# A change to a kernel

A Trainium2 kernel in raw Bass for eight cores. Each change is traced through the code before it is run; then its result is given, and at the end why.

## The inputs

From the reference program:

~~~python
kernel_name = 'mk_seq_preln_d1_jaxref_1024_a85a97'
def setup_inputs(seed: int = 0):
    np.random.seed(seed)
    _w = jnp.asarray
    def _L0_attn_setup():
        import jax, jax.numpy as jnp
        import numpy as np
        DIM = 1024
        NUM_HEADS = 16
        HEAD_DIM = DIM // NUM_HEADS
        SCALE = HEAD_DIM ** (-0.5)
        key = jax.random.key(seed)
        k1, k2, k3 = jax.random.split(key, 3)
        x = jax.random.normal(k1, (4, 2048, DIM), dtype=jnp.float32)
        w_qkv = jax.random.normal(k2, (DIM, 3 * DIM), dtype=jnp.float32) * DIM ** (-0.5)
        b_qkv = jnp.zeros((3 * DIM,), dtype=jnp.float32)
        w_proj = jax.random.normal(k3, (DIM, DIM), dtype=jnp.float32) * DIM ** (-0.5)
        b_proj = jnp.zeros((DIM,), dtype=jnp.float32)
        return {'x': x, 'w_qkv': w_qkv, 'b_qkv': b_qkv, 'w_proj': w_proj, 'b_proj': b_proj}
    _L0_attn_in = _L0_attn_setup()
    def _L0_ffn_setup():
        import jax, jax.numpy as jnp
        import numpy as np
        MANT_BITS = 8
        _PWL_X = jnp.linspace(-4.0, 4.0, 33, dtype=jnp.float32)
        _PWL_Y = 0.5 * _PWL_X * (1.0 + jax.lax.erf(_PWL_X / jnp.sqrt(jnp.float32(2.0))))
        def float2fix(x, mantissa_bits):
            s = jnp.float32(2.0 ** mantissa_bits)
            q = jnp.round(x * s) / s
            return x + jax.lax.stop_gradient(q - x)
        def pwlin_gelu_basic(x, mantissa_bits_in, mantissa_bits_out):
            xq = float2fix(x, mantissa_bits_in)
            y = jnp.interp(xq, _PWL_X, _PWL_Y)
            y = jnp.where(xq > 4.0, xq, jnp.where(xq < -4.0, jnp.float32(0.0), y))
            return float2fix(y, mantissa_bits_out)
        key = jax.random.key(seed)
        k_x, k_w1, k_b1, k_w2, k_b2 = jax.random.split(key, 5)
        dim, ff_dim = (1024, 4096)
        B, S = (32, 512)
        sc1 = 1.0 / np.sqrt(dim)
        sc2 = 1.0 / np.sqrt(ff_dim)
        return {'x': jax.random.normal(k_x, (B, S, dim), dtype=jnp.float32), 'w1': jax.random.uniform(k_w1, (dim, ff_dim), jnp.float32, -sc1, sc1), 'b1': jax.random.uniform(k_b1, (ff_dim,), jnp.float32, -sc1, sc1), 'w2': jax.random.uniform(k_w2, (ff_dim, dim), jnp.float32, -sc2, sc2), 'b2': jax.random.uniform(k_b2, (dim,), jnp.float32, -sc2, sc2)}
    _L0_ffn_in = _L0_ffn_setup()
    _d = {
        "L0_attn_x": _L0_attn_in["x"],
        "L0_attn_w_qkv": _L0_attn_in["w_qkv"],
        "L0_attn_b_qkv": _L0_attn_in["b_qkv"],
        "L0_attn_w_proj": _L0_attn_in["w_proj"],
        "L0_attn_b_proj": _L0_attn_in["b_proj"],
        "L0_ffn_w1": _L0_ffn_in["w1"],
        "L0_ffn_b1": _L0_ffn_in["b1"],
        "L0_ffn_w2": _L0_ffn_in["w2"],
        "L0_ffn_b2": _L0_ffn_in["b2"],
    }
    _x0 = _d["L0_attn_x"]
    _d["L0_attn_x"] = jax.random.normal(jax.random.fold_in(jax.random.key(seed), 1), (16, 2048, 1024), dtype=_x0.dtype)
    del _x0
    return _d
~~~

## The kernel

This version passes the check below. Parts that the changes do not touch are left out, as marked.

~~~python
import contextlib
import numpy as np
import concourse.bass as bass
import concourse.mybir as mybir
from concourse.bass_utils import run_bass_kernel_spmd
F32 = mybir.dt.float32
BF16 = mybir.dt.bfloat16
I32 = mybir.dt.int32
I16 = mybir.dt.int16
AF = mybir.ActivationFunctionType
ALU = mybir.AluOpType
AX = mybir.AxisListType
NSEQ = 2
S = 2048
D = 1024
FF = 4096
NDC = 8
NTT = 16
NPAIR = 8
NG = NSEQ * NPAIR
QB = 256
NQB = S // QB
NKT = S // 128
TB = 512
NB = NSEQ * S // TB
NHM = FF // 128
NHP = NHM // 2
# ... lines 28 to 33 stand in the diff
GUARD = 60.0
class Slots:
    def __init__(self, slots):
        self.free = [(k, None) for k in slots]
    def take(self):
        return self.free.pop(0)
    def give(self, k, user):
        self.free.append((k, user))
class Lane:
    def __init__(self, lo, hi, tasks):
        self.lo, self.hi = lo, hi
        self.tasks = [gen for gen, _ in tasks]
        self.units = sum(n for _, n in tasks)
        self.done = 0
    def step(self, t):
        if t < self.lo:
            return
        if t + 1 >= self.hi:
            yield from self.pump(1 << 30)
        else:
            yield from self.pump(-(-self.units * (t + 1 - self.lo) // (self.hi - self.lo)) - self.done)
    def pump(self, n):
        while n > 0 and self.tasks:
            try:
                got = next(self.tasks[0])
                n -= 1
                self.done += 1
                yield from got
            except StopIteration as e:
                if e.value:
                    yield from e.value
                self.tasks.pop(0)
class Plan:
    def __init__(self):
        self.index = {}
        self.count = {}
        self.bank = {}
        self.bank_prev = {}
        self.slot = {}
# ... lines 73 to 85 stand in the diff
        self.count[kind] = self.count.get(kind, 0) + 1
# ... lines 87 to 93 stand in the diff
        self.later.setdefault(self.clock + dt, []).extend(items)
    def tick(self):
        out = self.later.pop(self.clock, [])
        self.clock += 1
        done = []
        for item in out:
# ... lines 100 to 106 stand in the diff
            return [item] + [("w1load", i) for i in range(5)]
        return [item]
    def load_x(self, unit, ring):
# ... lines 110 to 113 left out
    def transposes(self, unit):
        self.open_bank(unit, self.fbank)
        self.close_bank(unit, self.fbank)
        return unit
    def qk_tile(self, g, which, tb):
        unit = ("qk", g, which, tb)
        self.open_bank(unit, self.fbank)
        for dc in range(NDC - 1):
            yield [("qkm", unit, dc)]
        self.close_bank(unit, self.fbank)
        yield [("qkm", unit, NDC - 1), unit]
    def qk_task(self, g):
        for which in (1, 0):
            for tb in range(4):
                for items in self.qk_tile(g, which, tb):
# ... lines 129 to 137 stand in the diff
    def v_task(self, s, nb, tts):
        for tt in tts:
            unit = ("v", s, nb, tt)
            self.open_bank(unit, self.fbank)
            for dc in range(NDC - 1):
                yield [("vm", unit, dc)]
            self.close_bank(unit, self.fbank)
            items = [("vm", unit, NDC - 1), unit]
# ... lines 146 to 152 left out
        for tt in range(8):
# ... lines 154 to 177 left out
        for item in (("gn", 0, 1), ("gn", 0, 0), ("gd", 0)):
# ... lines 179 to 182 left out
    def ln1_task(self):
        late = None
        for gi in range(4):
            tts = range(4 * gi, 4 * gi + 4)
            yield [self.load_x(("xb", tt), self.xring) for tt in tts]
            for tt in tts:
                yield [("stat1", tt)]
            yield [("rstd1", gi)]
            for tt in tts:
# ... lines 192 to 201 stand in the diff
        for tt in range(3):
            yield [("pl", s, tt)]
        for tt in range(n):
            yield self.proj_load(s, tt, self.xring)
    def proj_rows(self, s, tt):
        items = [self.transposes(("trp", s, tt))]
        return items + [("pl", s, tt + 3)] if tt + 3 < NTT else items
    def proj_task(self, s, ahead, banks):
        yield self.proj_rows(s, 0)
        for tt in range(NTT):
            if tt + 1 < NTT:
                yield self.proj_rows(s, tt + 1)
            for nb in range(2):
                unit = ("proj", s, tt, nb)
                self.open_bank(unit, banks)
                for dc in range(NDC - 1):
                    yield [("projm", unit, dc)]
                self.close_bank(unit, banks)
                items = [("projm", unit, NDC - 1), unit]
                if nb == 1:
                    items.append(("x1", s, tt))
                    self.number(f"xs{self.slot[('xp', s, tt)]}", ("x1", s, tt))
                    self.xring.give(self.slot[("xp", s, tt)], ("x1", s, tt))
                    if tt + ahead < NTT:
                        items += self.proj_load(s, tt + ahead, self.xring)
                yield items
    def ln2_task(self, b, ring):
        s, tb = divmod(b, 4)
        first = [("rstd2", b)]
        late = None
        for i in range(5):
            if i < 4:
# ... lines 234 to 293 stand in the diff
        for items in self.proj_ahead(1, 2):
            yield from items
    def w1_unit(self, k):
        b, hp = divmod(k, NHP)
        for h in range(2):
            for dc in range(NDC - 1):
                yield [("w1m", k, h, dc)]
            yield [("w1m", k, h, NDC - 1), ("w1", k, h)]
    def w2_half(self, b, h):
        j, half = divmod(h, 2)
        tt, nb = divmod(j, 2)
        unit = ("w2", b, tt, nb)
        first = []
# ... lines 307 to 310 left out
        for i in range(15):
            yield first + [("w2m", unit, 16 * half + i)]
            first = []
        items = [("w2m", unit, 16 * half + 15)]
# ... lines 315 to 323 left out
        self.lanes = []
# ... lines 325 to 328 left out
    def ffn_step(self, k):
        b, hp = divmod(k, NHP)
        hh = k - NHP - 1
        pre, fill, post = [], [], []
# ... lines 333 to 346 left out
        for lane in self.lanes:
            pre += lane.step(k)
        n = 0
        while gens:
            left = []
            for gen in gens:
                items = next(gen, None)
# ... lines 354 to 371 left out
    def wait_ge(self, sem, v):
        if v > self.passed.get(sem.name, 0):
            self.passed[sem.name] = v
            self.e.wait_ge(sem, v)
# ... lines 376 to 383 left out
def build():
    nc = bass.Bass("TRN2", target_bir_lowering=False, dynamic_dma_scratch_size=16384)
    plan = Plan()
# ... lines 387 to 404 left out
    es = contextlib.ExitStack()
    with es:
        def sb(name, shape, dt, st=None):
            return (st or es).enter_context(nc.sbuf_tensor(name, shape, dt))
        sem = {name: es.enter_context(nc.semaphore(name)) for name in SEMS}
        identb = sb("identb", [128, 128], BF16)
        ones32 = sb("ones32", [128, 32], BF16)
        onesq = sb("onesq", [128, 128], BF16)
        bqt = sb("bqt", [128, 16], F32)
        b1t = sb("b1t", [128, 32], F32)
        c025 = sb("c025", [128, 1], F32)
        gb = sb("gb", [128, NG], F32)
        gm = sb("gm", [128, 4], F32)
        gmb = sb("gmb", [128, 2], BF16)
# ... lines 419 to 424 left out
        xntm = sb("xntm", [128, 2, 1024], BF16)
        ceps = sb("ceps", [128, 1], F32)
        esX = contextlib.ExitStack()
# ... lines 428 to 436 stand in the diff
        wv = sb("wv", [128, NDC, 512], BF16, esA)
        vt0 = sb("vt0", [128, NTT, 8 * 65], BF16, esA)
        bvbc = sb("bvbc", [128, 1024], F32, esA)
        sq = sb("sq", [128, 4, 512], BF16, esA)
        stg = sb("stg", [128, 2, NDC, 128], BF16, esA)
# ... lines 442 to 451 stand in the diff
        wpj = sb("wpj", [128, NDC, D], BF16, esA)
        xmore = sb("xmore", [128, 1024], F32, esA)
        vt = [vt0, vt1]
        esA.close()
        esB = contextlib.ExitStack()
        w1s = sb("w1s", [128, 5, NDC, 128], BF16, esB)
        w2b = sb("w2b", [128, NHM, D], BF16, esB)
        n16 = sb("n16", [128, 3, 1024], I16, esB)
        nf = sb("nf", [128, 2, 1024], I16, esB)
        g0 = sb("g0", [128, 2, 1024], F32, esB)
        g1 = sb("g1", [128, 2, 1024], F32, esB)
        gbuf0 = sb("gbuf0", [128, NHM, TB], BF16, esB)
        gbuf1 = sb("gbuf1", [128, NHM, TB], BF16, esB)
        t32 = sb("t32", [128, 2, 512], I32, esB)
        b2bc = sb("b2bc", [128, 1024], F32, esB)
        gbuf = [gbuf0, gbuf1]
        esB.close()
        xslot = [xin[:, i, :] for i in range(3)] + [xmore[:]] + [xext[:, i, :] for i in range(4)]
        NROW = {"xa": 0, "xb": 16}
        def evacuated(unit):
            kind = unit[0]
            if kind == "tr0":
                return sem["tr0_a"], ix[unit] + 1
            if kind == "qk" and unit[1] == 0:
                return sem["qk_a"], ix[unit] + 1
            if kind == "qk":
                return sem["qk_v"], ix[unit] + 1 - 8
            return sem[{"tr1": "tr1_v", "tr2": "tr2_v", "trp": "trp_v", "v": "v_v", "gn": "gm_v", "gd": "gg_v", "proj": "proj_v",
                        "w2": "t32_v"}[kind]], ix[unit] + 1
# ... lines 481 to 498 left out
        N_EXP = NG * PAIR
        PV0_END = 12 * PAIR
        def tensor(engine):
            e = Once(engine)
            def bank_free(unit):
# ... lines 504 to 510 stand in the diff
                for c in range(NDC):
                    ins = engine.transpose(pt[:, c * 128:(c + 1) * 128], src[:, c * 128:(c + 1) * 128], identb[:])
                ins.then_inc(signal, 1)
            def qk_matmul(unit, dc):
                _, g, which, tb = unit
                s = g // NPAIR
                if dc == 0:
                    e.wait_ge(sem[f"wqk{g % 2}"], 32 * (g // 2 + 1))
                    if s == 0:
                        e.wait_ge(sem["tr0_a"], 4 * tb + 4)
# ... lines 521 to 527 stand in the diff
            def v_matmul(unit, dc):
                _, s, nb, tt = unit
                if dc == 0:
                    e.wait_ge(sem["wv"], 16 * (2 * s + nb + 1))
                    if s == 0:
                        e.wait_ge(sem["tr0_a"], tt + 1)
# ... lines 534 to 554 stand in the diff
            def guard_norms(unit):
                _, g, which = unit
                bank_free(unit)
# ... lines 558 to 571 stand in the diff
                if kind == "tr0":
                    row_transposes(a, xntm[:, plan.row[a], :], (sem["ap0_a"], a[1] + 1), sem["tr0_mm"])
                elif kind == "tr1":
                    row_transposes(a, xntm[:, plan.row[a], :], (sem["ap1_v"], a[1] + 1), sem["tr1_mm"])
                elif kind == "tr2":
                    b, i = a[1:]
                    if b < 2:
                        row_transposes(a, xntm[:, plan.row[a], :], (sem["ap2_v"], 4 * b + i + 1), sem["tr2_mm"])
                    else:
                        row_transposes(a, xntm[:, plan.row[a], :], (sem["ap2_a"], 4 * b - 8 + i + 1), sem["tr2_mm"])
                elif kind == "trp":
                    n = 16 * a[1] + a[2]
                    row_transposes(a, arow[:, n % 3, :], (sem[f"pl{n % 3}"], 16 * (n // 3 + 1)), sem["trp_mm"])
# ... lines 585 to 595 left out
                    w1_matmul(*a[1:])
                elif kind == "w2m":
                    w2_matmul(a[1], a[2])
# ... lines 599 to 615 stand in the diff
            def product(n):
                g, m = divmod(n, PAIR)
                t, j = divmod(n, NKS)
# ... lines 619 to 634 stand in the diff
                ins.then_inc(sem["pv_mm"], 1)
            def w1_matmul(k, h, dc):
                b, hp = divmod(k, NHP)
                i = 2 * k + h
                if dc == 0:
                    e.wait_ge(sem[f"w1in{i % 5}"], 16 * (i // 5 + 1))
                    e.wait_ge(sem["tr2_v"], 4 * b + 4)
                    if k < 2:
# ... lines 643 to 649 stand in the diff
            def w2_matmul(unit, hm):
                _, b, tt, nb = unit
                if hm == 0:
# ... lines 653 to 674 stand in the diff
        def vector(engine):
            e = Once(engine)
            chain = [0]
            stat_n = [0]
            def linked(ins):
                ins.then_inc(sem["chain_v"], 1)
# ... lines 681 to 709 left out
            def stats0(gi):
                sl = slice(4 * gi, 4 * gi + 4)
# ... lines 712 to 719 left out
            def apply(unit, row, unit_x, ready, done):
                j = plan.row[unit]
                k = plan.slot[unit_x]
                e.wait_ge(*ready)
                row_free(e, row)
# ... lines 725 to 731 stand in the diff
                _, g, which, tb = unit
                dst = (qp, kp)[which][:, g % 3, tb * 512:(tb + 1) * 512]
                n = ix[unit]
                e.wait_ge(*evacuated(unit))
                if n >= 8:
                    _, gg, ww, _ = plan_qk[n - 8 if n < 12 else n - 4]
                    e.wait_ge(sem["gn_mm"], ix[("gn", gg, ww)] + 1)
                engine.tensor_tensor(squares(n), dst, dst, ALU.mult).then_inc(sem["sq_v"], 1)
            def item(a):
# ... lines 741 to 746 left out
                elif kind == "rstd1":
                    sl = slice(16 + 4 * a[1], 20 + 4 * a[1])
                    e.wait_ge(sem["st1_v"], 4 * a[1] + 4)
                    rstd(lnst[:, sl, :], lnr[:, sl, :], 1.0, sem["rs1_v"])
# ... lines 751 to 756 left out
                elif kind == "qk":
                    _, g, which, tb = a
                    p = g % NPAIR
                    if g > 0:
                        e.wait_ge(sem["qk_mm"], ix[a] + 1)
                        e.wait_ge(sem["consts"], 32)
# ... lines 763 to 775 stand in the diff
                    e.wait_ge(sem["ones_v"], 2)
                    if s == 1:
                        e.wait_ge(sem["pv_mm"], (4 + 4 * nb) * PAIR)
# ... lines 779 to 792 stand in the diff
                elif kind == "b1":
                    e.wait_ge(sem["later"], 48)
                    engine.tensor_scalar(b1t[:], b1t[:], 256.0, None, ALU.mult).then_inc(sem["b1_v"], 1)
                elif kind == "b2":
                    e.wait_ge(sem["b2in"], 16)
                    engine.tensor_scalar(b2bc[:], b2bc[:], 256.0, None, ALU.mult).then_inc(sem["b2_v"], 1)
                elif kind == "trp":
# ... lines 800 to 802 left out
                    row_copy(a, pl[:, n % 4, :, :], sem["trp_mm"], sem["trp_v"])
                elif kind == "proj":
# ... lines 805 to 814 stand in the diff
                    engine.tensor_tensor(xslot[k][:, cols], xslot[k][:, cols], bpbc[:, cols], ALU.add
                                         ).then_inc(sem["x1_v"], 1)
                elif kind == "x1":
                    _, s, tt = a
                    e.wait_ge(sem["x1_v"], 2 * (16 * s + tt) + 2)
                    row_stats(plan.slot[("xp", s, tt)], st2[:, 16 * s + tt, :], sem["st2_v"])
                elif kind == "rstd2":
                    sl = slice(4 * a[1], 4 * a[1] + 4)
                    e.wait_ge(sem["st2_v"], 4 * a[1] + 4)
                    rstd(st2[:, sl, :], lnr[:, sl, :], 256.0, sem["rs2_v"])
# ... lines 825 to 827 left out
                elif kind == "tr2":
                    _, b, i = a
                    if b >= 2:
                        e.wait_ge(sem["w1_mm"], NHM * (b - 1))
# ... lines 832 to 834 left out
                    row_copy(a, xn2[:, b % 2, :, i * 128:(i + 1) * 128], sem["tr2_mm"], sem["tr2_v"])
                elif kind == "w1" and a[2] == 1:
                    parts(a[1])
                elif kind == "act":
                    interpolate(a[1])
# ... lines 840 to 846 stand in the diff
                if t >= 4:
                    e.wait_ge(sem[f"att_st{t % 4}"], 16 * (t // 4))
                engine.tensor_tensor(att[:, t % 4, :, :], o[:, :, 0:64],
                                     rc[:, t % 2, :].rearrange("q (j c) -> q j c", c=1).to_broadcast([128, 4, 64]),
                                     ALU.mult).then_inc(sem["att_v"], 1)
            def parts(k):
# ... lines 853 to 859 left out
                engine.tensor_scalar(nf[:, k % 2, :], n16[:, nb3, :], -64, None, ALU.bitwise_and).then_inc(sem["nf_v"], 1)
# ... lines 861 to 863 left out
            def interpolate(k):
# ... lines 865 to 876 left out
                e.wait_ge(sem["exp_a"], N_EXP)
# ... lines 878 to 886 left out
            def add_out(a):
                _, b, tt, nb = a
                j = ix[a]
                k = plan.slot[("xr", b, tt)]
# ... lines 891 to 897 stand in the diff
                engine.scalar_tensor_tensor(xslot[k][:, cols], t32[:, j % 2, :], 1.0 / 256.0, xslot[k][:, cols],
                                            ALU.mult, ALU.add).then_inc(sem["res_v"], 1)
            engine.memset(onesq[:], 1.0 / 32.0)
            engine.memset(c025[:], 0.25)
            engine.memset(ceps[:], EPS)
            engine.memset(ones32[:], 1.0).then_inc(sem["const_v"], 1)
            for v_ in vt:
                engine.memset(v_[:].rearrange("q t (h j) -> q t h j", j=65)[:, :, :, 64:65], 1.0
# ... lines 906 to 917 stand in the diff
            for pre, fill, post in plan.ffn:
                for a in pre + fill + post:
                    item(a)
        def scalar(engine):
            e = Once(engine)
            def item(a):
                kind = a[0]
                if kind == "stats0":
                    sl = slice(4 * a[1], 4 * a[1] + 4)
                    e.wait_ge(sem["const_v"], 1)
                    e.wait_ge(sem["st0_v"], 4 * a[1] + 4)
                    engine.activation(lnr[:, sl, 1], lnst[:, sl, 1], AF.Sqrt, bias=ceps[:, 0:1]
                                      ).then_inc(sem["sqrt_a"], 1)
                elif kind == "ap0":
                    apply(a, ("xa", a[1]), (sem["rs0_v"], a[1] // 4 + 1), sem["ap0_a"])
                elif kind == "ap2" and a[1] >= 2:
# ... lines 934 to 940 stand in the diff
                elif kind == "qk" and a[1] == 0:
# ... lines 942 to 948 stand in the diff
                    if a[2] == 0 and a[1] > 0:
                        gelus(a[1] - 1)
                elif kind == "gelu":
                    gelus(a[1])
            def apply(unit, unit_x, ready, done):
                j = plan.row[unit]
                k = plan.slot[unit_x]
                e.wait_ge(*ready)
                e.wait_ge(*x_in(unit_x))
                row_free(e, unit)
                r = lnr[:, LN_AT(unit), :]
                engine.activation(xntm[:, j, :], xslot[k], AF.Identity, bias=r[:, 1:2], scale=r[:, 0:1]).then_inc(done, 1)
# ... lines 961 to 967 stand in the diff
                e.wait_ge(sem["w1_mm"], 2 * k + h + 1)
# ... lines 969 to 975 stand in the diff
                if k >= 2:
                    e.wait_ge(sem["act_v"], k - 1)
                engine.activation(g0[:, k % 2, :], nf[:, k % 2, :], AF.Gelu, bias=0.0, scale=1.0 / 256.0)
                engine.activation(g1[:, k % 2, :], nf[:, k % 2, :], AF.Gelu, bias=c025[:, 0:1], scale=1.0 / 256.0
# ... lines 980 to 989 stand in the diff
                for a in pre + fill + post:
                    item(a)
        def gpsimd(engine):
            e = Once(engine)
            def item(a):
# ... lines 995 to 1002 left out
                elif kind == "load_wv":
                    s, nb = a[1:]
                    e.wait_ge(sem["v_mm"], ix[("v", *((s, 0) if nb else (s - 1, 1)), NTT - 1)] + 1)
                    wv_in(nb)
                elif kind == "load_later":
                    engine.dma_start(out=bpbc[:], in_=bproj.partition_broadcast(128)).then_inc(sem["later"], 16)
                    engine.dma_start(out=b1t[:], in_=b1.rearrange("(c q) -> q c", q=128),
                                     allow_slow_non_contiguous=True).then_inc(sem["later"], 16)
                    engine.dma_start(out=wpj[:], in_=wproj.rearrange("(c q) n -> q c n", q=128)
                                     ).then_inc(sem["later"], 16)
                elif kind == "cast_w1":
                    hm = a[1]
# ... lines 1015 to 1017 left out
                elif kind == "load_xn":
                    tb = a[1]
                    e.wait_ge(sem["stg0"], 16 * (2 * tb + 2))
                    e.wait_ge(sem["stg1"], 16 * (2 * tb + 2))
                    e.wait_ge(sem["qk_mm"], ix[("qk", NPAIR - 1, 0, tb)] + 1)
                    e.wait_ge(sem["v_mm"], 2 * NTT)
                    engine.dma_start(out=xn[:, :, tb * 512:(tb + 1) * 512], in_=xnd[tb]).then_inc(sem[f"xn{tb}"], 16)
# ... lines 1025 to 1028 left out
            def wqk_in(g):
                p, k = g % NPAIR, g % 2
                for i in range(2):
                    engine.dma_start(out=wqk[:, k, i, :, :],
                                     in_=wqkv[:, i * D + p * 128:i * D + (p + 1) * 128].rearrange(
                                         "(c q) n -> q c n", q=128)).then_inc(sem[f"wqk{k}"], 16)
            def wv_in(nb):
                engine.dma_start(out=wv[:], in_=wqkv[:, 2 * D + nb * 512:2 * D + (nb + 1) * 512].rearrange(
                    "(c q) n -> q c n", q=128)).then_inc(sem["wv"], 16)
# ... lines 1038 to 1051 left out
        def sync(engine):
            e = Once(engine)
            def load_row(unit, src):
# ... lines 1055 to 1069 left out
                engine.dma_start(out=xslot[k], in_=src).then_inc(sem[f"xl{k}"], 16)
# ... lines 1071 to 1078 left out
            def item(a):
# ... lines 1080 to 1086 left out
                elif kind in ("xc", "xr"):
                    s, tb = divmod(a[1], 4)
                    row = tb * TB + a[2] * 128
# ... lines 1090 to 1096 left out
                elif kind == "pl":
                    _, s, tt = a
# ... lines 1099 to 1106 left out
                elif kind == "x1":
                    _, s, tt = a
# ... lines 1109 to 1116 left out
                    e.wait_ge(sem["att_v"], NG * NQB)
                    engine.dma_start(out=b2bc[:], in_=b2.partition_broadcast(128)).then_inc(sem["b2in"], 16)
# ... lines 1119 to 1122 left out
                    e.wait_ge(sem["att_v"], t + 1)
# ... lines 1124 to 1127 left out
                elif kind == "w2" and a[3] == 1:
                    _, b, tt, nb = a
# ... lines 1130 to 1154 left out
        rows = [u for u in ROWS(plan)]
# ... lines 1156 to 1196 left out
    for pre, fill in plan.att:
# ... lines 1198 to 1200 left out
    for pre, fill, post in plan.ffn:
# ... lines 1202 to 1226 left out
~~~

## The check

Each version is built for the chip and then run in the instruction-level simulator with its race detector on. The run must end, and the outputs must be finite and agree with the reference within bounds. A version can fail by a data race, a semaphore race, a deadlock, NaN or inf, wrong values, a read of memory that it has not written, or a refusal by the build. The simulator fills memory that was never written with NaN and refuses most reads of bytes that still belong to an earlier tile.

## Change 1, to the kernel above

~~~diff
--- before.py
+++ after.py
@@ -28,6 +28,11 @@
 NKS = NKT // 2
 PAIR = NQB * NKS
 NST = NB * NHP
+NDS = NG * PAIR // 2
+GDS = PAIR // 2
+QUOTA = 4
+B_PV = 6
+B_FILL = 7
 SCALE = 64.0 ** -0.5
 EPS = 1e-5
 RSQ_MAGIC = 1597463007.0
@@ -73,13 +78,19 @@
         self.slot_prev = {}
         self.row = {}
         self.later = {}
+        self.small = []
         self.clock = 0
-        self.fbank = Slots(range(2))
-        self.obank = Slots(range(2))
+        self.open_unit = None
+        self.closed = False
+        self.fbank = Slots([4, 5, B_FILL])
         self.xring = Slots(range(8))
         self.pro = list(self.prologue())
-        self.att = [self.att_step(n) for n in self.att_steps()]
+        self.pro_users = [u for k, u in self.fbank.free if k != B_FILL]
+        self.fbank.free = [(k, u) for k, u in self.fbank.free if k == B_FILL]
+        self.att = [self.att_step(d) for d in self.att_steps()]
         self.after_att = list(self.between())
+        self.fbank.free.append((5, None))
+        self.obank = Slots([B_PV, 4])
         self.ffn = [self.ffn_step(k) for k in self.ffn_steps()]
     def number(self, kind, key):
         self.index[(kind, *key)] = self.count.get(kind, 0)
@@ -87,7 +98,10 @@
     def open_bank(self, unit, ring):
         k, prev = ring.take()
         self.bank[unit], self.bank_prev[unit] = k, prev
+        self.open_unit = unit
     def close_bank(self, unit, ring):
+        self.open_unit = None
+        self.closed = True
         self.number(unit[0], unit[1:])
         ring.give(self.bank[unit], unit)
     def at(self, dt, *items):
@@ -100,7 +114,7 @@
             done.extend(self.now(item))
         return done
     def now(self, item):
-        if item[0] in ("gn", "gd"):
+        if item[0] in ("gn", "gd", "tr1", "tr2"):
             self.open_bank(item, self.fbank)
             self.close_bank(item, self.fbank)
         elif item[0] == "w1first":
@@ -129,9 +143,9 @@
                     if items[-1][0] == "qk" and which == 0 and g == NPAIR - 1:
                         items = items + [("load_xn", tb)]
                     if len(items) > 1 and tb == 3:
-                        self.at(2, ("gn", g, which))
+                        self.small.insert(0, ("gn", g, which))
                         if which == 0:
-                            self.at(10, ("gd", g))
+                            self.at(3, ("gd", g))
                             if g + 2 < NG:
                                 items = items + [("load_wqk", g + 2)]
                     yield items
@@ -192,10 +206,11 @@
                 yield [("ap1", tt)]
                 self.xring.give(self.slot[("xb", tt)], ("ap1", tt))
                 if late is not None:
-                    yield [self.transposes(("tr1", late))]
+                    self.small.append(("tr1", late))
+                    yield []
                 late = tt
+        self.small.append(("tr1", late))
         yield []
-        yield [self.transposes(("tr1", late))]
     def proj_load(self, s, tt, ring):
         return [self.load_x(("xp", s, tt), ring)]
     def proj_ahead(self, s, n):
@@ -234,60 +249,85 @@
                 first.append(self.load_x(("xc", b, i), ring))
                 yield first
                 first = []
-            if late is not None:
+            if late is not None and b < 2:
+                self.small.append(("tr2", b, late))
+                yield []
+            elif late is not None:
                 yield [self.transposes(("tr2", b, late))]
             if i < 4:
                 yield [("ap2", b, i)]
                 ring.give(self.slot[("xc", b, i)], ("ap2", b, i))
                 late = i
-    def pause(self, n):
-        for _ in range(n):
-            yield []
     def ffn_start(self):
-        self.at(16, ("w1first",))
+        self.at(8, ("w1first",))
         yield []
     def att_steps(self):
         qk, v = self.qk_task, self.v_task
-        self.lanes = [
-            Lane(0, 6 * PAIR - 1, [(qk(1), 64), (v(0, 1, range(0, 4)), 32), (qk(2), 64), (v(0, 1, range(4, 8)), 32),
-                                   (qk(3), 64), (v(0, 1, range(8, 12)), 32), (qk(4), 64),
-                                   (v(0, 1, range(12, 16)), 32), (qk(5), 64), (qk(6), 64), (qk(7), 64)]),
-            Lane(PAIR // 2, 6 * PAIR - 64, [(self.ln1_task(), 58)]),
-            Lane(6 * PAIR + 6, 8 * PAIR - 16, [(v(1, 0, range(16)), 128), (qk(8), 64)]),
-        ]
+        self.first = [(GDS * max(g - 2, 0), qk(g)) for g in (1, 2, 3, 4)] + [
+            (0, v(0, 1, range(16))), (3 * GDS, qk(5)), (4 * GDS, qk(6)), (5 * GDS, qk(7)), (6 * GDS - 6, v(1, 0, range(16))),
+            (6 * GDS, qk(8)), (7 * GDS, qk(9)), (8 * GDS + 1, v(1, 1, range(16)))]
+        self.first += [(GDS * (g - 2), qk(g)) for g in range(10, 16)] + [(0, self.ffn_start())]
+        self.second = [(8 * GDS + 3, self.proj_task(0, 2, self.fbank))]
+        self.rows = [(2, 2, self.ln1_task()), (NDS - 64, 2, self.ln2_task(0, self.xring)),
+                     (NDS - 64, 2, self.ln2_task(1, self.xring))]
         self.over = False
         self.w2n = 0
-        for n in range(NG * PAIR):
-            if n == 6 * PAIR:
+        for d in range(NDS):
+            if d == 6 * GDS:
                 self.xext_users = [u for k, u in self.xring.free if k >= 4]
                 self.xring.free = [(k, u) for k, u in self.xring.free if k < 4]
-            if n == 8 * PAIR:
-                self.lanes.append(Lane(n, NG * PAIR - 8, [
-                    (qk(9), 64), (v(1, 1, range(0, 4)), 32), (qk(10), 64), (v(1, 1, range(4, 8)), 32),
-                    (qk(11), 64), (v(1, 1, range(8, 12)), 32), (qk(12), 64), (v(1, 1, range(12, 16)), 32),
-                    (qk(13), 64), (qk(14), 64), (self.proj_ahead(0, 2), 5), (self.pause(24), 24), (qk(15), 64),
-                    (self.ffn_start(), 1), (self.proj_task(0, 2, self.fbank), 272)]))
-            if n == 14 * PAIR + 16:
-                self.lanes.append(Lane(n, NG * PAIR - 4, [(self.ln2_task(0, self.xring), 12),
-                                                          (self.ln2_task(1, self.xring), 12)]))
-            yield n
-    def att_step(self, n):
-        g, m = divmod(n, PAIR)
+            yield d
+        assert not self.first and not self.second and not self.rows and not self.small and self.open_unit is None
+    def fill_step(self, d):
+        self.closed = False
+        if self.open_unit is None and self.small:
+            return self.now(self.small.pop(0))
+        out = []
+        if self.open_unit is None:
+            ready = [row for row in (self.first, self.second) if row and row[0][0] <= d]
+            if not ready:
+                return out
+            self.source = ready[0]
+        n = 0
+        while n < QUOTA and not self.closed:
+            try:
+                got = next(self.source[0][1])
+            except StopIteration:
+                self.source.pop(0)
+                if not self.source or self.source[0][0] > d:
+                    return out
+                continue
+            n += 1
+            out += got
+        return out
+    def att_step(self, d):
+        g, m = divmod(d, GDS)
         pre, fill = [], []
         if m == 0 and 1 <= g <= 11:
             pre += [("cast_w1", hm) for hm in range(3 * g - 3, min(3 * g, NHM))]
-        if n == PAIR:
+        if d == GDS:
             pre.append(("b1",))
-        if self.over and n % 6 == 0 and self.w2n < NHM:
+        if self.over and d % 2 == 0 and self.w2n < NHM:
             pre.append(("w2load", self.w2n))
             self.w2n += 1
-        for item in self.tick():
-            self.over = self.over or item[0] == "w1first"
-            pre.append(item)
-        for lane in self.lanes:
-            fill += lane.step(n)
-        if n > 1 and n % NKS == 1:
-            self.later.setdefault(self.clock + 1, []).append(("tail", n // NKS - 1))
+        if d == 8 * GDS:
+            for items in self.proj_ahead(0, 2):
+                pre += items
+        for item in self.later.pop(self.clock, []):
+            if item[0] in ("gn", "gd"):
+                self.small.insert(0, item)
+            else:
+                self.over = self.over or item[0] == "w1first"
+                pre += self.now(item)
+        self.clock += 1
+        fill += self.fill_step(d)
+        if self.rows and d >= self.rows[0][0] and d % self.rows[0][1] == 0 and not any(u[0][:2] == "tr" for u in self.small):
+            try:
+                fill += next(self.rows[0][2])
+            except StopIteration:
+                self.rows.pop(0)
+        if d % 4 == 1 and d >= 5:
+            self.later.setdefault(self.clock, []).append(("tail", (d - 5) // 4))
         return pre, fill
     def between(self):
         yield ("tail", NG * NQB - 1)
@@ -428,9 +468,7 @@
         xext = sb("xext", [128, 4, 1024], F32, esX)
         esX.close()
         xn2 = sb("xn2", [128, 2, NDC, TB], BF16)
-        pS = es.enter_context(nc.psum_tensor("pS", [128, 2, 1024], F32))
-        pO = es.enter_context(nc.psum_tensor("pO", [128, 2, 512], F32))
-        pF = es.enter_context(nc.psum_tensor("pF", [128, 2, 512], F32))
+        ps = es.enter_context(nc.psum_tensor("ps", [128, 8, 512], F32))
         esA = contextlib.ExitStack()
         xn = sb("xn", [128, NDC, S], BF16, esA)
         wqk = sb("wqk", [128, 2, 2, NDC, 128], BF16, esA)
@@ -442,10 +480,9 @@
         vt1 = sb("vt1", [128, NTT, 8 * 65], BF16, esA)
         qp = sb("qp", [128, 3, S], BF16, esA)
         kp = sb("kp", [128, 3, S], BF16, esA)
-        PT = sb("PT", [128, 4, 1024], BF16, esA)
+        PT = sb("PT", [128, 6, 1024], BF16, esA)
         att = sb("att", [128, 4, 4, 64], BF16, esA)
         rc = sb("rc", [128, 2, 4], F32, esA)
-        sb("gap", [128, 704], F32, esA)
         arow = sb("arow", [128, 3, 1024], BF16, esA)
         bpbc = sb("bpbc", [128, 1024], F32, esA)
         pl = sb("pl", [128, 4, NPAIR, 128], BF16, esA)
@@ -504,7 +541,7 @@
                 if plan.bank_prev[unit] is not None:
                     e.wait_ge(*evacuated(plan.bank_prev[unit]))
             def row_transposes(unit, src, ready, signal):
-                pt = pF[:, plan.bank[unit], :].bitcast(BF16)
+                pt = ps[:, plan.bank[unit], :].bitcast(BF16)
                 e.wait_ge(sem["ident"], 16)
                 e.wait_ge(*ready)
                 bank_free(unit)
@@ -521,7 +558,7 @@
                     else:
                         e.wait_ge(sem[f"xn{tb}"], 16)
                     bank_free(unit)
-                ins = engine.matmul(pF[:, plan.bank[unit], :], wqk[:, g % 2, which, dc, :],
+                ins = engine.matmul(ps[:, plan.bank[unit], :], wqk[:, g % 2, which, dc, :],
                                     xn[:, dc, tb * 512:(tb + 1) * 512], start=(dc == 0), stop=(dc == NDC - 1))
                 if dc == NDC - 1:
                     ins.then_inc(sem["qk_mm"], 1)
@@ -534,21 +571,20 @@
                     else:
                         e.wait_ge(sem[f"xn{tt // 4}"], 16)
                     bank_free(unit)
-                ins = engine.matmul(pF[:, plan.bank[unit], :], xn[:, dc, tt * 128:(tt + 1) * 128], wv[:, dc, :],
+                ins = engine.matmul(ps[:, plan.bank[unit], :], xn[:, dc, tt * 128:(tt + 1) * 128], wv[:, dc, :],
                                     start=(dc == 0), stop=(dc == NDC - 1))
                 if dc == NDC - 1:
                     ins.then_inc(sem["v_mm"], 1)
             def proj_matmul(unit, dc):
                 _, s, tt, nb = unit
                 i = (16 * s + tt) % 4
-                bank = pF if s == 0 else pO
                 if dc == 0:
                     e.wait_ge(sem["later"], 48)
                     e.wait_ge(sem["trp_v"], 16 * s + tt + 1)
                     bank_free(unit)
                     if s == 1 and tt == 0:
                         e.wait_ge(sem["att_v"], NG * NQB)
-                ins = engine.matmul(bank[:, plan.bank[unit], :], pl[:, i, dc, :], wpj[:, dc, nb * 512:(nb + 1) * 512],
+                ins = engine.matmul(ps[:, plan.bank[unit], :], pl[:, i, dc, :], wpj[:, dc, nb * 512:(nb + 1) * 512],
                                     start=(dc == 0), stop=(dc == NDC - 1))
                 if dc == NDC - 1:
                     ins.then_inc(sem["proj_mm"], 1)
@@ -558,14 +594,14 @@
                 e.wait_ge(sem["const_v"], 1)
                 for j in range(4):
                     e.wait_ge(sem["sq_v"], ix[("qk", g, which, j)] + 1)
-                    ins = engine.matmul(pF[32 * j:32 * j + 32, plan.bank[unit], :], ones32[:],
+                    ins = engine.matmul(ps[32 * j:32 * j + 32, plan.bank[unit], :], ones32[:],
                                         squares(ix[("qk", g, which, j)]), start=True, stop=True,
                                         tile_position=(0, 32 * j))
                 ins.then_inc(sem["gn_mm"], 1)
             def guard_sum(unit):
                 bank_free(unit)
                 e.wait_ge(sem["gmb_v"], ix[unit] + 1)
-                engine.matmul(pF[:, plan.bank[unit], 0:1], onesq[:], gmb[:, 0:1], start=True, stop=True
+                engine.matmul(ps[:, plan.bank[unit], 0:1], onesq[:], gmb[:, 0:1], start=True, stop=True
                               ).then_inc(sem["gd_mm"], 1)
             def item(a):
                 kind = a[0]
@@ -599,17 +635,20 @@
             def scores(n):
                 g, m = divmod(n, PAIR)
                 qb, j = divmod(m, NKS)
-                r, sl = g % 3, n % 2
+                r, sl = g % 3, n % 3
                 cols = slice(qb * QB, (qb + 1) * QB)
                 e.wait_ge(*qk_out(g, 0, qb // 2))
                 e.wait_ge(*qk_out(g, 1, j // 2))
-                if n >= 2:
-                    e.wait_ge(sem["exp_a"], n - 1)
+                if n >= 3:
+                    e.wait_ge(sem["exp_a"], n - 2)
+                if n == 2:
+                    for u in plan.pro_users:
+                        e.wait_ge(*evacuated(u))
                 for i in range(2):
                     kt = 2 * j + i
                     for h in range(2):
                         rows = slice(64 * h, 64 * h + 64)
-                        ins = engine.matmul(pS[:, sl, h * 512 + i * QB:h * 512 + (i + 1) * QB],
+                        ins = engine.matmul(ps[:, 2 * sl + h, i * QB:(i + 1) * QB],
                                             kp[rows, r, kt * 128:(kt + 1) * 128], qp[rows, r, cols],
                                             start=True, stop=True, skip_group_check=True)
                 ins.then_inc(sem["sc_mm"], 1)
@@ -619,16 +658,16 @@
                 s, p = divmod(g, NPAIR)
                 nb, head = divmod(2 * p, 8)
                 e.wait_ge(sem["exp_a"], n + 1)
-                if j == 0 and t >= 2:
-                    e.wait_ge(sem["att_v"], t - 1)
+                if j == 0 and t >= 1:
+                    e.wait_ge(sem["att_v"], t)
                 for i in range(2):
                     kt = 2 * j + i
                     e.wait_ge(*evacuated(("v", s, nb, kt)))
                     for h in range(2):
                         for qt in range(2):
                             at = h * 512 + i * QB + qt * 128
-                            ins = engine.matmul(pO[:, t % 2, (qt * 2 + h) * 65:(qt * 2 + h + 1) * 65],
-                                                PT[:, n % 4, at:at + 128],
+                            ins = engine.matmul(ps[:, B_PV, (qt * 2 + h) * 65:(qt * 2 + h + 1) * 65],
+                                                PT[:, n % 6, at:at + 128],
                                                 vt[nb][:, kt, (head + h) * 65:(head + h + 1) * 65],
                                                 start=(kt == 0 and h == 0 and qt == 0), stop=(kt == NKT - 1),
                                                 skip_group_check=True)
@@ -643,7 +682,7 @@
                         e.wait_ge(sem["exp_a"], N_EXP)
                     else:
                         e.wait_ge(sem["n16_a"], 2 * (k - 2) + 2)
-                ins = engine.matmul(pS[:, k % 2, h * 512:(h + 1) * 512], w1s[:, i % 5, dc, :], xn2[:, b % 2, dc, :],
+                ins = engine.matmul(ps[:, 2 * (k % 2) + h, :], w1s[:, i % 5, dc, :], xn2[:, b % 2, dc, :],
                                     start=(dc == 0), stop=(dc == NDC - 1))
                 if dc == NDC - 1:
                     ins.then_inc(sem["w1_mm"], 1)
@@ -653,22 +692,24 @@
                     bank_free(unit)
                     e.wait_ge(sem["w2in"], 16 * NHM)
                 e.wait_ge(sem["act_v"], b * NHP + hm // 2 + 1)
-                ins = engine.matmul(pO[:, plan.bank[unit], :], gbuf[b % 2][:, hm, tt * 128:(tt + 1) * 128],
+                ins = engine.matmul(ps[:, plan.bank[unit], :], gbuf[b % 2][:, hm, tt * 128:(tt + 1) * 128],
                                     w2b[:, hm, nb * 512:(nb + 1) * 512], start=(hm == 0), stop=(hm == NHM - 1))
                 if hm == NHM - 1:
                     ins.then_inc(sem["w2_mm"], 1)
             for a in plan.pro:
                 item(a)
-            for n, (pre, fill) in enumerate(plan.att):
+            for d, (pre, fill) in enumerate(plan.att):
                 for a in pre:
                     item(a)
-                scores(n)
-                if n >= 2:
-                    product(n - 2)
+                scores(2 * d)
+                scores(2 * d + 1)
+                if d >= 2:
+                    product(2 * d - 4)
+                    product(2 * d - 3)
                 for a in fill:
                     item(a)
-            product(NG * PAIR - 2)
-            product(NG * PAIR - 1)
+            for n in range(NG * PAIR - 4, NG * PAIR):
+                product(n)
             for pre, fill, post in plan.ffn:
                 for a in pre + fill + post:
                     item(a)
@@ -725,7 +766,7 @@
                 r = lnr[:, LN_AT(unit), :]
                 engine.tensor_scalar(xntm[:, j, :], xslot[k], r[:, 0:1], r[:, 1:2], ALU.mult, ALU.add).then_inc(done, 1)
             def row_copy(unit, dst, mm, done):
-                pt = pF[:, plan.bank[unit], :].bitcast(BF16)
+                pt = ps[:, plan.bank[unit], :].bitcast(BF16)
                 e.wait_ge(mm, ix[unit] + 1)
                 engine.tensor_copy(dst, pt.rearrange("q (c w) -> q c w", w=128)).then_inc(done, 1)
             def square(unit):
@@ -763,13 +804,13 @@
                         if g >= 3:
                             e.wait_ge(sem["sc_mm"], (g - 2) * PAIR)
                         engine.tensor_scalar((qp, kp)[which][:, g % 3, tb * 512:(tb + 1) * 512],
-                                             pF[:, plan.bank[a], :], bqt[:, which * 8 + p:which * 8 + p + 1], None,
+                                             ps[:, plan.bank[a], :], bqt[:, which * 8 + p:which * 8 + p + 1], None,
                                              ALU.add).then_inc(sem["qk_v"], 1)
                     square(a)
                 elif kind == "v":
                     _, s, nb, tt = a
                     dst = vt[nb][:, tt, :].rearrange("q (h j) -> q h j", j=65)[:, :, 0:64]
-                    src = pF[:, plan.bank[a], :].rearrange("q (h j) -> q h j", j=64)
+                    src = ps[:, plan.bank[a], :].rearrange("q (h j) -> q h j", j=64)
                     add = bvbc[:, nb * 512:(nb + 1) * 512].rearrange("q (h j) -> q h j", j=64)
                     e.wait_ge(sem["v_mm"], ix[a] + 1)
                     e.wait_ge(sem["consts"], 32)
@@ -779,14 +820,14 @@
                     engine.tensor_tensor(dst, src, add, ALU.add).then_inc(sem["v_v"], 1)
                 elif kind == "gn":
                     e.wait_ge(sem["gn_mm"], ix[a] + 1)
-                    engine.tensor_reduce(gm[:, a[2]:a[2] + 1], pF[:, plan.bank[a], :], AX.X, ALU.max
+                    engine.tensor_reduce(gm[:, a[2]:a[2] + 1], ps[:, plan.bank[a], :], AX.X, ALU.max
                                          ).then_inc(sem["gm_v"], 1)
                 elif kind == "gd":
                     g = a[1]
                     e.wait_ge(sem["gm_v"], max(ix[("gn", g, 0)], ix[("gn", g, 1)]) + 1)
                     engine.tensor_tensor(gmb[:, 0:1], gm[:, 0:1], gm[:, 1:2], ALU.add).then_inc(sem["gmb_v"], 1)
                     e.wait_ge(sem["gd_mm"], ix[a] + 1)
-                    engine.tensor_scalar(gm[:, 2:3], pF[:, plan.bank[a], 0:1], -0.5 * SCALE * 1.02, GUARD,
+                    engine.tensor_scalar(gm[:, 2:3], ps[:, plan.bank[a], 0:1], -0.5 * SCALE * 1.02, GUARD,
                                          ALU.mult, ALU.add).then_inc(sem["gg_v"], 1)
                     e.wait_ge(sem["gg_v"], ix[a] + 1)
                     engine.tensor_scalar(gb[:, g:g + 1], gm[:, 2:3], 0.0, None, ALU.min).then_inc(sem["gb_v"], 1)
@@ -805,10 +846,9 @@
                     _, s, tt, nb = a
                     k = plan.slot[("xp", s, tt)]
                     cols = slice(nb * 512, (nb + 1) * 512)
-                    bank = pF if s == 0 else pO
                     e.wait_ge(sem["proj_mm"], ix[a] + 1)
                     e.wait_ge(*x_in(("xp", s, tt)))
-                    engine.tensor_tensor(xslot[k][:, cols], bank[:, plan.bank[a], :], xslot[k][:, cols], ALU.add
+                    engine.tensor_tensor(xslot[k][:, cols], ps[:, plan.bank[a], :], xslot[k][:, cols], ALU.add
                                          ).then_inc(sem["proj_v"], 1)
                     e.wait_ge(sem["later"], 48)
                     e.wait_ge(sem["proj_v"], ix[a] + 1)
@@ -840,7 +880,7 @@
                 elif kind == "w2":
                     add_out(a)
             def normalize(t):
-                o = pO[:, t % 2, 0:260].rearrange("q (j c) -> q j c", c=65)
+                o = ps[:, B_PV, 0:260].rearrange("q (j c) -> q j c", c=65)
                 e.wait_ge(sem["pv_mm"], (t + 1) * NKS)
                 engine.reciprocal(rc[:, t % 2, :], o[:, :, 64]).then_inc(sem["rec_v"], 1)
                 e.wait_ge(sem["rec_v"], t + 1)
@@ -891,7 +931,7 @@
                 cols = slice(nb * 512, (nb + 1) * 512)
                 e.wait_ge(sem["w2_mm"], j + 1)
                 e.wait_ge(sem["b2_v"], 1)
-                engine.tensor_tensor(t32[:, j % 2, :], pO[:, plan.bank[a], :], b2bc[:, cols], ALU.add
+                engine.tensor_tensor(t32[:, j % 2, :], ps[:, plan.bank[a], :], b2bc[:, cols], ALU.add
                                      ).then_inc(sem["t32_v"], 1)
                 e.wait_ge(sem["t32_v"], j + 1)
                 e.wait_ge(*x_in(("xr", b, tt)))
@@ -906,12 +946,11 @@
                               ).then_inc(sem["ones_v"], 1)
             for a in plan.pro:
                 item(a)
-            done = 0
-            for n, (pre, fill) in enumerate(plan.att):
+            for d, (pre, fill) in enumerate(plan.att):
                 for a in pre:
                     item(a)
-                if n > 1 and n % NKS == 1:
-                    normalize(n // NKS - 1)
+                if d >= 5 and d % 4 == 1:
+                    normalize((d - 5) // 4)
                 for a in fill:
                     item(a)
             normalize(NG * NQB - 1)
@@ -934,7 +973,7 @@
                     e.wait_ge(sem["rs2_v"], a[1] + 1)
                     apply(a, ("xc", a[1], a[2]), x_in(("xc", a[1], a[2])), sem["ap2_a"])
                 elif kind == "tr0":
-                    pt = pF[:, plan.bank[a], :].bitcast(BF16)
+                    pt = ps[:, plan.bank[a], :].bitcast(BF16)
                     e.wait_ge(sem["tr0_mm"], a[1] + 1)
                     engine.copy(xn[:, :, a[1] * 128:(a[1] + 1) * 128], pt.rearrange("q (c w) -> q c w", w=128)
                                 ).then_inc(sem["tr0_a"], 1)
@@ -942,7 +981,7 @@
                     _, g, which, tb = a
                     e.wait_ge(sem["qk_mm"], ix[a] + 1)
                     e.wait_ge(sem["consts"], 32)
-                    engine.activation((qp, kp)[which][:, 0, tb * 512:(tb + 1) * 512], pF[:, plan.bank[a], :],
+                    engine.activation((qp, kp)[which][:, 0, tb * 512:(tb + 1) * 512], ps[:, plan.bank[a], :],
                                       AF.Identity, bias=bqt[:, which * 8:which * 8 + 1]).then_inc(sem["qk_a"], 1)
                 elif kind == "w1":
                     fixed(a[1], a[2])
@@ -961,7 +1000,8 @@
             def exps(g, n):
                 e.wait_ge(sem["sc_mm"], n + 1)
                 e.wait_ge(sem["gb_v"], g + 1)
-                engine.activation(PT[:, n % 4, :], pS[:, n % 2, :], AF.Exp, bias=gb[:, g:g + 1], scale=SCALE
+                sl = n % 3
+                engine.activation(PT[:, n % 6, :].rearrange("q (h n) -> q h n", h=2), ps[:, 2 * sl:2 * sl + 2, :], AF.Exp, bias=gb[:, g:g + 1], scale=SCALE
                                   ).then_inc(sem["exp_a"], 1)
             def fixed(k, h):
                 hm = 2 * (k % NHP) + h
@@ -969,7 +1009,7 @@
                 e.wait_ge(sem["b1_v"], 1)
                 if k >= 3:
                     e.wait_ge(sem["act_v"], k - 2)
-                engine.activation(n16[:, k % 3, h * 512:(h + 1) * 512], pS[:, k % 2, h * 512:(h + 1) * 512],
+                engine.activation(n16[:, k % 3, h * 512:(h + 1) * 512], ps[:, 2 * (k % 2) + h, :],
                                   AF.Identity, bias=b1t[:, hm:hm + 1], scale=1.0).then_inc(sem["n16_a"], 1)
             def gelus(k):
                 e.wait_ge(sem["nf_v"], k + 1)
@@ -980,10 +1020,11 @@
                                   ).then_inc(sem["gelu_a"], 1)
             for a in plan.pro:
                 item(a)
-            for n, (pre, fill) in enumerate(plan.att):
+            for d, (pre, fill) in enumerate(plan.att):
                 for a in pre:
                     item(a)
-                exps(n // PAIR, n)
+                exps(d // GDS, 2 * d)
+                exps(d // GDS, 2 * d + 1)
                 for a in fill:
                     item(a)
             for pre, fill, post in plan.ffn:
~~~

### Trace

1. Hunks in order.
 - Constants: NDS = 512 double steps, GDS = 32, QUOTA = 4, B_PV = 6, B_FILL = 7.
 - Plan: fbank [4,5,7] in the prologue, then bank 7 alone, then 5 added; obank [6,4] for the FFN; `tr1`/`tr2`/`gn`/`gd` queue in `small`.
 - Schedule: `first`, `second`, `rows` and `fill_step` replace the attention lanes.
 - Memory: one `ps` [128,8,512] replaces pS, pO, pF; PT goes from 4 to 6 slots; `gap` goes.
 - Tensor: score slot n % 3 on banks 2sl+h; PV on bank 6 only; products trail by two double steps; w1 on banks 2(k%2)+h.
 - Vector and scalar: `normalize` at d ≥ 5, d % 4 == 1; two exps per step over two banks; the other reads are renamed to `ps`.

2. Are score banks 4 and 5 free of the prologue? Scores(0) and (1) use banks 0-3. Scores(2), at d = 1, has `if n == 2: for u in plan.pro_users: e.wait_ge(*evacuated(u))`. Those users are the last on banks 4 and 5, and older users are chained by `bank_prev`. Scores(3) reuses banks 0,1 under `exp_a >= 1`, which is exp 0. The last, scores(1023), slot 0, waits 1021, which is exp 1020. This rotation is covered.

3. Do the two heads write one bank at once? Heads use rows 0-63 and 64-127, different row tiles, which the Trainium skill says may not meet in one PSUM bank. Here h selects `2 * sl + h`, so the banks differ. Both i writes of one head share a row tile and have disjoint columns with `start=True`; nothing accumulates there.

4. PT: exps(n) writes n % 6 with only `sc_mm` and `gb_v` waits printed. At step d the queue issues scores 2d and 2d+1, then products 2d-4 and 2d-3. Before scores(2d), product 2d-5 has been issued. Exp 2d overwrites the tile of 2d-6, exp 2d+1 that of 2d-5. The Trainium skill states that matmuls complete in program order, so `sc_mm` carries the release. At d = 511 products 1018 and 1019 run; the trailing loop issues 1020 to 1023. The activation's output `q (h n)` matches `at = h * 512 + i * QB + qt * 128`.

5. A single PV bank: product(8), t = 1, runs at d = 6 and waits `att_v >= 1`. Normalize(0) runs at d = 5 and waits `pv_mm >= 8`; products 6 and 7 were issued in d = 5 before fill. Vector work ahead of it is fill of d ≤ 4 and pre of d = 5, all ahead of the tensor wait. No cycle arises. At the end normalize(126) is at d = 509 and 127 follows the loop.

6. Fill bank 7: a qk tile has eight yields, hence two steps of four; `close_bank` sets `closed`, so a step never crosses a tile. After tile 3 the next step pops `gn`, placed at index 0. `gd` comes back three or so steps later. On vector every previous evacuation precedes the next one in the same item order, so `bank_free` on a one-bank ring stalls but does not cycle. The square of the next tile waits `gn_mm`, and that `gn` is already earlier in the tensor order.

7. Is each input planned before its consumer? qk1 and qk2 take about 38 steps plus a few `tr1`; qk3 ends near 63, qk4 starts at 64 and ends near 87, and v(0,1) ends near 124. Product(256), needing it, is at d = 130. qk(g) starts no earlier than 32(g-2), after scores of pair g-3, matching `sc_mm >= (g - 2) * PAIR`. v(1,0) begins about 186, after qk7 and its `load_xn`; its use is d = 258. v(1,1) begins no earlier than 257, where product 511 has just been issued, matching its `pv_mm >= 512` wait. qk15 starts no earlier than 416 and ends near 436.

8. Does proj finish? Sixteen rows at five steps make about 80. Gaps near 347-352, 371-384 and 403-416, then everything after 436, give over 100, and eight `tr2` take a step each. It ends near 500, before the asserts. The xring holds two proj rows and one ln2 row of four slots.

9. `proj_ahead(0, 2)` is now pre of d = 256. It loads rows tt = 0..2, query blocks 0 and 1, whose last attention tiles are t = 56 and 57, stored by tails at 230 and 234. Tail 63 comes only at 258. The wait in `pl` is left out. If it asks for the whole sequence the sync queue would stop behind itself; the row's own data needs no such wait.

10. FFN banks: the new ring entries carry no predecessor. Product(1023) waits `exp_a >= 1024` on tensor before any FFN work, so banks 4 and 5 are read out. Bank 6 has `att_v >= NG * NQB` for proj s = 1, tt = 0, and later users follow on that queue. w1's banks have `exp_a >= N_EXP`.

11. SBUF overlay, in bytes from the shared base. PT adds 4096 and `gap` removes 2816, so everything after moves 1280. `arow` starts at 133664, `wpj` spans 152096-168480, `xmore` 168480-172576. In B, gbuf1 ends at 167936, t32 is 167936-172032, `b2bc` 172032-176128, so B still sets the total and no space is lost.

12. New overlaps: wpj's tail with t32, and xmore's last 544 bytes with b2bc. t32 is written after `w2_mm`, and tensor's in-order completion puts seq-1 proj matmuls before it if they are planned first. For b2bc the printed load waits `att_v` only. Slot 3 had to be retired before t32 even in the old layout; where it retires, and where b2 is issued, stand in omitted lines. This remains open, not shown to fail.

13. Weighing: the printed banks, PT slots and task order all close. Two risks stay on unseen lines: the b2bc load over a live xmore (a data race) and the early `pl` waits (a deadlock). The riskiest printed access, exps into PT, is closed by `e.wait_ge(sem["sc_mm"], n + 1)` with products issued ahead. The forecast is a pass, held with moderate confidence.

Verdict before the run: it passes the check (chance of passing: 60 in 100).

### Result

The version failed with a data race.

~~~text
RaceCondition: Single-core race (core 0)
WRITE(b2bc) without proper synchronization with prior op WRITE(xmore) that updates xl3 to 176, but this WRITE only waited on xl3 >= 160. Both are SDMA packets (numbered per (queue, engine) ring, over the whole run, in the order their producers registered them): prior is packets on HWDGE queue of SP (qSPDynamicHW) engines 0,1,2,3,4,5,6,7,8,9,10,11,12,13,14,15 (#257 on engine 0); current is packets on HWDGE queue of SP (qSPDynamicHW) engines 0,1,2,3,4,5,6,7,8,9,10,11,12,13,14,15 (#266 on engine 0): same ring (engine 0), but no packet from #257 up to (not including) #266 carries DMB or WB, and a  [cut]
Prior Instruction I-638 :  SP DMACopy out=[dt.float32@xmore_set:[[1024, 128], [1, 1024]]] in=[dt.float32@x_set+2621440:[[1024, 128], [1, 1024]]] queue=qSPDynamicHW mode=Copy oob_is_err=True cce_op=AluOpType.bypass single_packet=False ant_dge_precooked=True  update:S[xl3]+=16
Current Instruction I-657 :  SP DMACopy out=[dt.float32@b2bc_set:[[1024, 128], [1, 1024]]] in=[dt.float32@b2_set:[[0, 128], [1, 1024]]] queue=qSPDynamicHW mode=Copy oob_is_err=True cce_op=AluOpType.bypass single_packet=False ant_dge_precooked=True  update:S[b2in]+=16
~~~

## Trying a fix

Step 12 found it: I-657 writes `b2bc` (172032-176128) over the last 544 bytes of `xmore`, which I-638 fills, raising `xl3` to 176; the write knows only 160. Dropping `gap` set it off. `b2bc` needs bytes that `att_v` retires: `vt1` gives them; `gap` returns at 3552 bytes.

~~~diff
--- before.py
+++ after.py
@@ -484,4 +484,5 @@
         att = sb("att", [128, 4, 4, 64], BF16, esA)
         rc = sb("rc", [128, 2, 4], F32, esA)
+        sb("gap", [128, 888], F32, esA)
         arow = sb("arow", [128, 3, 1024], BF16, esA)
         bpbc = sb("bpbc", [128, 1024], F32, esA)
@@ -495,4 +496,5 @@
         w2b = sb("w2b", [128, NHM, D], BF16, esB)
         n16 = sb("n16", [128, 3, 1024], I16, esB)
+        b2bc = sb("b2bc", [128, 1024], F32, esB)
         nf = sb("nf", [128, 2, 1024], I16, esB)
         g0 = sb("g0", [128, 2, 1024], F32, esB)
@@ -501,5 +503,4 @@
         gbuf1 = sb("gbuf1", [128, NHM, TB], BF16, esB)
         t32 = sb("t32", [128, 2, 512], I32, esB)
-        b2bc = sb("b2bc", [128, 1024], F32, esB)
         gbuf = [gbuf0, gbuf1]
         esB.close()
~~~

`b2bc` now lies at 81920-86016 inside `vt1`, whose last product precedes the awaited `att_v`. The gap puts `arow` at 137216, still under `gbuf0` columns 30 and 31; `wpj` ends with `gbuf1` at 172032 and `xmore` coincides with `t32`. Both overlays end at 176128, so space does not grow. The remaining risk is the retirement of slot 3 before `t32`, likely unchanged, or a later hidden race. Chance of passing: 80 in 100.

The patched version passed the check.

The run confirms that separating `b2bc` from `xmore` cures the race; it was not run on a chip. "Dropping `gap` set it off" is false: that moved `xmore` down 2816 bytes, and the growth of `PT` moved it up 4096. `arow` is not wholly "under `gbuf0`": 4096 of its 6144 bytes lie under `gbuf1`. The patch adds no wait and keeps six `PT` slots. The total stays; the gap spends the spare room of `esA`.

## Why change 1 failed

A wait protects reused bytes only if the count it waits for is reached after the last access to the old buffer has finished. This follows from the two stacks sharing addresses. Before the change the pair needed no such wait: `xmore` occupied 167200-171296 and ended 736 bytes below the bias buffer.

The Trainium skill says that a shared ring does not order two writes. On a chip, two live buffers sharing bytes could let bias values replace row values not yet added, or the reverse.

The trace in hindsight. Step 12 found the place and then let it go: it left the overlap "open, not shown to fail". Step 13 even named it as a data race, but placed it "on unseen lines", called `exps` into `PT` the riskiest printed access although the `b2bc` load's wait was printed, and still forecast a pass.

What went unchecked was whether slot 3 is used after `att_v` reaches `NG * NQB`. The printed code points there: `proj_matmul` makes sequence 1 wait for exactly that value, `proj_task` takes its rows through `self.xring`, that ring keeps slots `k < 4`, and `[xmore[:]]` is slot 3. So the wait does not mark the end of this use. The retirement argument concerned `t32`, which is written only after `w2_mm`; it covers no load released at `att_v`.

Step 11's sums are right, but its "no space is lost" answers capacity alone. Step 9's possible deadlock on early `pl` loads did not occur: the patched version keeps that schedule and passes. It also keeps an overlap of `t32` with `xmore`, now over the same 4096 bytes, and the check accepts it; `wpj` now ends where `t32` begins.

To carry over. When a change resizes or moves a buffer in one of two overlaid SBUF stacks, recompute which buffers now share bytes, and for each new pair test whether the first write of the incoming buffer, by a DMA or an engine, is ordered after the last access to the old one or only after an earlier phase.
